# A change to a kernel

A Trainium2 kernel in Tile for eight cores. Each change is traced through the code before it is run; then its result is given, and at the end why.

## The inputs

From the reference program:

~~~python
kernel_name = 'mk_prb_d1_jaxref_r8_c0c512'
~~~

The reference program's inputs, by name, type and shape, before any split over the cores:

~~~text
L0_attn_hidden_states: bfloat16 [2, 512, 512]
L0_attn_qkv_w: bfloat16 [12288, 512]
L0_attn_out_w: bfloat16 [512, 4096]
L0_attn_gate_w: bfloat16 [4096, 512]
L0_attn_norm_w: bfloat16 [4096]
L0_ffn_W_base: bfloat16 [512, 512]
L0_ffn_b_base: bfloat16 [512]
L0_ffn_W_router: bfloat16 [8, 512]
L0_ffn_A: bfloat16 [8, 16, 512]
L0_ffn_B: bfloat16 [8, 512, 16]
~~~

## The kernel

This version passes the check below.

~~~python
import ml_dtypes
import numpy as np
from contextlib import ExitStack
import concourse.bass as bass
from concourse import mybir
F32 = mybir.dt.float32
BF16 = mybir.dt.bfloat16
AF = mybir.ActivationFunctionType
ALU = mybir.AluOpType
GROUPS = [list(range(8))]
ALL = ("core_a", "core_b", "hbm")
PIECES = [
    (0, (0, 1, 2, 3), 0, 512),
    (1, (0,), 0, 512),
    (1, (1,), 0, 512),
    (1, (2,), 0, 512),
    (1, (3,), 0, 256),
    (1, (3,), 256, 512),
]
def input_shard_spec():
    return {
        "L0_attn_qkv_w": (ALL, None),
        "L0_attn_gate_w": (ALL, None),
        "L0_attn_out_w": (None, ALL),
        "L0_attn_norm_w": (ALL,),
    }
def _slopes():
    h = np.arange(32, dtype=np.float64) + 1.0
    base = 1.0 / 2.0 ** (8.0 / 32)
    factor = 1.0 - 1 / (31 + 1e-05) + 1e-05
    return (base**h) * factor
def _tables():
    sl = _slopes().reshape(8, 1, 4, 1)
    t = np.arange(128)
    d = (t[None, :] - t[:, None])[None, :, None, :]
    dm = (np.exp(-sl * np.maximum(d, 0)) * (d >= 0)).reshape(8, 128, 512)
    qd = np.broadcast_to(np.exp(-sl * (t + 1.0)), (8, 128, 4, 128)).reshape(8, 128, 512)
    kd = np.exp(-sl[..., 0] * (127.0 - t)[None, :, None])
    kl = np.concatenate([kd, np.broadcast_to(np.exp(-sl[..., 0] * 128.0), (8, 128, 4))], axis=2)
    hi = kl.astype(ml_dtypes.bfloat16)
    lo = kl - hi.astype(np.float64)
    return np.concatenate([dm, qd, hi.astype(np.float64), lo], axis=2).astype(ml_dtypes.bfloat16)
def kernel(tc, ins, outs):
    nc = tc.nc
    x = ins["L0_attn_hidden_states"]
    qkv_w, gate_w = ins["L0_attn_qkv_w"], ins["L0_attn_gate_w"]
    out_w, norm_w = ins["L0_attn_out_w"], ins["L0_attn_norm_w"]
    W_base, b_base = ins["L0_ffn_W_base"], ins["L0_ffn_b_base"]
    W_router, A, B = ins["L0_ffn_W_router"], ins["L0_ffn_A"], ins["L0_ffn_B"]
    out = outs[0]
    table_dram = nc.inline_tensor(_tables(), name="table")
    rp = np.arange(128) % 16
    sel_np = np.zeros((128, 4, 128), ml_dtypes.bfloat16)
    for c in range(4):
        sel_np[np.arange(128), c, 16 * c + rp] = 1.0
        sel_np[np.arange(128), c, 64 + 16 * c + rp] = 1.0
    sel_dram = nc.inline_tensor(sel_np.reshape(128, 512), name="selmat")
    with ExitStack() as ctx:
        cst = ctx.enter_context(tc.tile_pool(name="cst", bufs=1))
        wk = ctx.enter_context(tc.tile_pool(name="wk", bufs=2))
        ps = ctx.enter_context(
            tc.tile_pool(name="ps", bufs=2, space=bass.MemoryType.PSUM)
        )
        dr = ctx.enter_context(tc.tile_pool(name="dr", bufs=1, space=bass.MemoryType.DRAM))
        ctx.enter_context(tc.manual_schedule())
        BUFS = {"proj": 3, "sc": 2, "at": 2, "misc": 1}
        def psum(shape, dt, tag, name):
            return ps.tile(shape, dt, name=name, tag=tag, bufs=BUFS[tag])
        xt = [cst.tile([128, 512], BF16, name=f"xt{i}") for i in range(4)]
        xt2 = [cst.tile([128, 2, 512], BF16, name=f"xu{i}") for i in range(2)]
        W = cst.tile([128, 4, 4, 384], BF16, name="W")
        gT = cst.tile([128, 4, 512], BF16, name="gT")
        owT = cst.tile([128, 4, 512], BF16, name="owT")
        wbT = cst.tile([128, 4, 512], BF16, name="wbT")
        AT = cst.tile([128, 4, 144], BF16, name="AT")
        TQ = cst.tile([128, 1040], BF16, name="TQ")
        kl = cst.tile([128, 8], F32, name="kl")
        nc.sync.dma_start(out=xt[0][:], in_=x[0, 0:128, :])
        tiny = cst.tile([128, 1], F32, name="tiny")
        warm = cst.tile([128, 512], BF16, name="warm")
        nc.vector.memset(tiny[:], 0.0)
        nc.vector.memset(warm[:], 1.0)
        for j in range(1, 4):
            nc.scalar.dma_start(out=xt[j][:], in_=x[0, 128 * j : 128 * j + 128, :])
        nc.scalar.activation(tiny[:], tiny[:], AF.Silu)
        pid = nc.sync.partition_id()
        for h in range(4):
            nc.sync.dma_start_transpose(W[:, :, h], qkv_w[384 * h : 384 * h + 384, :])
        xo = cst.tile([128, 512], BF16, name="xo")
        sel = cst.tile([128, 4, 128], BF16, name="sel")
        nw = cst.tile([128, 4], BF16, name="nw")
        bb = cst.tile([128, 512], BF16, name="bb")
        wr = cst.tile([16, 512], BF16, name="wr")
        bn = cst.tile([128, 4, 8, 16], BF16, name="bn")
        BT = cst.tile([128, 4, 128], BF16, name="BT")
        def own_loads():
            for b in range(2):
                nc.sync.dma_start(
                    out=xo[64 * b : 64 * b + 64, :],
                    in_=x[b].rearrange("(j s p) c -> s j p c", j=4, s=8)[
                        bass.ds(pid, 1)
                    ].rearrange("s j p c -> (s j) p c"),
                )
        def mid_loads():
            for i in range(2):
                nc.sync.dma_start(
                    out=xt2[i][:],
                    in_=x[1, 256 * i : 256 * i + 256, :].rearrange("(t p) c -> p t c", p=128),
                )
            nc.sync.dma_start(
                out=TQ[:], in_=table_dram[bass.ds(pid, 1)].rearrange("o p c -> (o p) c")
            )
            own_loads()
            with nc.allow_non_contiguous_dma(reason="small"):
                nc.sync.dma_start(out=nw[:], in_=norm_w[:].rearrange("(h p) -> p h", p=128))
            nc.sync.dma_start_transpose(gT[:], gate_w[:, :])
            nc.sync.dma_start_transpose(owT[:], out_w[:, :])
        def bn_loads():
            with nc.allow_non_contiguous_dma(reason="small"):
                for ob in range(4):
                    nc.gpsimd.dma_start(
                        out=bn[:, ob],
                        in_=B[:, 128 * ob : 128 * ob + 128, :].rearrange("e p r -> p e r"),
                    )
        def late_loads():
            nc.gpsimd.memset(wr[:], 0.0)
            nc.sync.dma_start(out=wr[0:8, :], in_=W_router[:, :])
            nc.sync.dma_start(
                out=sel[:], in_=sel_dram[:, :].rearrange("p (a m) -> p a m", a=4)
            )
            with nc.allow_non_contiguous_dma(reason="small"):
                nc.sync.dma_start(
                    out=bb[:],
                    in_=b_base[:].rearrange("(o c) -> o c", o=1).broadcast_to([128, 512]),
                )
            nc.sync.dma_start_transpose(AT[:, :, 0:128], A[:, :, :].rearrange("e r d -> (e r) d"))
            nc.sync.dma_start_transpose(AT[:, :, 128:144], wr[:])
            nc.sync.dma_start_transpose(wbT[:], W_base[:, :])
            nc.sync.dma_start_transpose(BT[:], bn[:].rearrange("p o e r -> p (o e r)"))
        ident = cst.tile([128, 128], BF16, name="ident")
        nc.gpsimd.affine_select(
            out=ident[:], in_=warm[:, 0:128], pattern=[[-1, 128]],
            compare_op=ALU.is_equal, fill=0.0, base=0, channel_multiplier=1,
        )
        mhalf = cst.tile([128, 1], F32, name="mhalf")
        nc.vector.memset(mhalf[:], -0.5)
        pwm = psum([128, 512], F32, "misc", "pwarm")
        NW = 8
        for i in range(NW):
            nc.tensor.matmul(
                pwm[:], warm[:, 0:128], warm[:], start=(i == 0), stop=(i == NW - 1)
            )
        xnT = [cst.tile([128, 4, 512], BF16, name=f"xnT{b}") for b in range(2)]
        xoT = cst.tile([128, 4, 128], BF16, name="xoT")
        def ln_stats(t):
            st = wk.tile([128, 6], F32, name="st", bufs=9)
            mv = wk.tile([128, 2], F32, name="mv", bufs=9)
            nc.vector.bn_stats(st[:], t)
            nc.vector.bn_aggr(mv[:], st[:])
            return mv
        def ln_rstd(mv):
            rs = wk.tile([128, 1], F32, name="rs", bufs=9)
            ve = wk.tile([128, 1], F32, name="ve", bufs=9)
            nc.vector.tensor_scalar(ve[:], mv[:, 1:2], 1e-5, None, op0=ALU.add)
            nc.gpsimd.tensor_tensor(rs[:], ve[:], mhalf[:], op=ALU.pow)
            return mv, rs
        def ln_norm(t, mr):
            mv, rs = mr
            xn = wk.tile([128, 512], BF16, name="xn", bufs=9)
            nc.vector.tensor_scalar(
                xn[:], t, mv[:, 0:1], rs[:], op0=ALU.subtract, op1=ALU.mult
            )
            return xn
        def transp(xn, t):
            for a in range(2):
                pt = psum([128, 2, 128], BF16, "sc", "pt")
                for k in range(2):
                    c = 128 * (2 * a + k)
                    nc.tensor.transpose(pt[:, k], xn[:, c : c + 128], ident[:])
                nc.scalar.copy(xnT[0][:, 2 * a : 2 * a + 2, t : t + 128], pt[:])
        q, v, s_ = {}, {}, {}
        tg = [cst.tile([128, 4, 512], F32, name=f"tg{b}") for b in range(2)]
        def proj_T(b, lhs, dest, func, scale):
            p = psum([128, 512], F32, "proj", "pp")
            for k in range(4):
                nc.tensor.matmul(
                    p[:], lhs(k), xnT[b][:, k], start=(k == 0), stop=(k == 3)
                )
            nc.scalar.activation(dest, p[:], func, scale=scale)
        def proj_v(b, j):
            p = psum([128, 4, 128], F32, "proj", "pv")
            for k in range(4):
                nc.tensor.matmul(
                    p[:], xnT[b][:, k, 128 * j : 128 * j + 128],
                    W[:, k, :, 256:384],
                    start=(k == 0), stop=(k == 3),
                )
            r = cst.tile([128, 4, 128], BF16, name=f"v{b}{j}")
            nc.scalar.activation(r[:], p[:], AF.Silu)
            v[b, j] = r
        KT = {
            (b, i): cst.tile([128, 4, 2, 128], BF16, name=f"K{b}{i}")
            for b in range(2) for i in range(2)
        }
        def kk(b, h, t):
            return KT[b, h // 2][:, t, h % 2]
        def silu_qk(b, h, o, p):
            if o == 0:
                q[b, h] = cst.tile([128, 512], BF16, name=f"q{b}{h}")
                nc.scalar.activation(q[b, h][:], p[:], AF.Silu)
            else:
                nc.scalar.activation(
                    KT[b, h // 2][:, :, h % 2], p[:].rearrange("p (a c) -> p a c", a=4), AF.Silu
                )
        def half_mm(p, h, o, t, w):
            for k in range(4):
                nc.tensor.matmul(
                    p, W[:, k, h, o : o + 128], xnT[0][:, k, t : t + w],
                    start=(k == 0), stop=(k == 3),
                )
        def half_out(p, h, o, c):
            if o == 0:
                if c == 0:
                    q[0, h] = cst.tile([128, 512], BF16, name=f"q0{h}")
                nc.scalar.activation(q[0, h][:, 256 * c : 256 * c + 256], p[:], AF.Silu)
            else:
                nc.scalar.activation(
                    KT[0, h // 2][:, 2 * c : 2 * c + 2, h % 2],
                    p[:].rearrange("p (a c) -> p a c", a=2), AF.Silu,
                )
        def proj_half(h, o, c):
            p = psum([128, 256], F32, "proj", "ph")
            half_mm(p[:], h, o, 256 * c, 256)
            half_out(p, h, o, c)
        def v_head(p, j, h):
            for k in range(4):
                nc.tensor.matmul(
                    p[:, h], xnT[0][:, k, 128 * j : 128 * j + 128], W[:, k, h, 256:384],
                    start=(k == 0), stop=(k == 3),
                )
        def proj_qk(b, h, o):
            p = psum([128, 512], F32, "proj", "pp")
            for k in range(4):
                nc.tensor.matmul(
                    p[:], W[:, k, h, o : o + 128], xnT[b][:, k], start=(k == 0), stop=(k == 3)
                )
            silu_qk(b, h, o, p)
        def proj_q(b, h):
            proj_qk(b, h, 0)
            q_dec(b, h)
        def proj_k(b, h):
            proj_qk(b, h, 128)
        def proj_g(b, h):
            proj_T(
                b, lambda k: gT[:, k, 128 * h : 128 * h + 128], tg[b][:, h], AF.Tanh, 0.5
            )
        ps_ = {}
        def score(b, h, hold=False):
            p = psum([128, 4, 128], F32, "sc", "psc")
            for t in range(4):
                nc.tensor.matmul(
                    p[:, t], kk(b, h, t), q[b, h][:, 128 * t : 128 * t + 128],
                    start=True, stop=True,
                )
            ps_[b, h] = p
            if not hold:
                mask(b, h)
        def mask(b, h):
            p = ps_[b, h]
            s = wk.tile([128, 4, 128], BF16, name="s", bufs=8)
            nc.vector.tensor_tensor(
                s[:], p[:],
                TQ[:, 128 * h : 128 * h + 128]
                .rearrange("p (o c) -> p o c", o=1)
                .broadcast_to([128, 4, 128]),
                op=ALU.mult,
            )
            s_[b, h] = s
        kt, vd, qd, KV = {}, {}, {}, {}
        def k_tok(b, i):
            kt[b, i] = cst.tile([128, 6, 128], BF16, name=f"kt{b}{i}")
            nc.sync.dma_start_transpose(
                kt[b, i][:], KT[b, i][:, 0:3].rearrange("p t h c -> p (t h c)")
            )
        def q_dec(b, h):
            qd[b, h] = cst.tile([128, 3, 128], BF16, name=f"qd{b}{h}")
            nc.gpsimd.tensor_tensor(
                qd[b, h][:],
                q[b, h][:, 128:512].rearrange("p (t c) -> p t c", t=3),
                TQ[:, 512 + 128 * h : 640 + 128 * h]
                .rearrange("p (o c) -> p o c", o=1)
                .broadcast_to([128, 3, 128]),
                op=ALU.mult,
            )
        def v_dec(b, j, eng="dve"):
            vd[b, j] = cst.tile([128, 4, 128], BF16, name=f"vd{b}{j}")
            if eng == "pool":
                nc.gpsimd.tensor_tensor(
                    vd[b, j][:], v[b, j][:],
                    kl[:, 0:4].rearrange("p (h o) -> p h o", o=1).broadcast_to([128, 4, 128]),
                    op=ALU.mult,
                )
                return
            for h in range(4):
                nc.vector.tensor_scalar(
                    vd[b, j][:, h], v[b, j][:, h], kl[:, h : h + 1], None, op0=ALU.mult
                )
        def state(b, j, tag="at"):
            p = psum([128, 4, 128], F32, tag, "pkv")
            for h in range(4):
                nc.tensor.matmul(
                    p[:, h], kt[b, h // 2][:, 2 * j + h % 2], vd[b, j][:, h],
                    start=True, stop=True,
                )
            KV[b, j] = cst.tile([128, 4, 128], BF16, name=f"KV{b}{j}")
            if j == 0:
                nc.scalar.copy(KV[b, j][:], p[:])
                return
            for h in range(4):
                nc.vector.scalar_tensor_tensor(
                    KV[b, j][:, h], KV[b, j - 1][:, h], kl[:, 4 + h : 5 + h], p[:, h],
                    op0=ALU.mult, op1=ALU.add,
                )
        y, sq, pa_ = {}, {}, {}
        def av(b, i, tag="at", hs=(0, 1, 2, 3)):
            n = len(hs)
            pa = psum([128, n, 128], F32, tag, "pa")
            for h in hs:
                ops = [(v[b, i][:, h], s_[b, h][:, i])]
                if i:
                    ops.append((KV[b, i - 1][:, h], qd[b, h][:, i - 1]))
                for m, (lt, rh) in enumerate(ops):
                    nc.tensor.matmul(
                        pa[:, h - hs[0]], lt, rh, start=(m == 0), stop=(m == len(ops) - 1)
                    )
            if hs[0] == 0:
                y[b, i] = wk.tile([128, 4, 128], BF16, name="y", bufs=4)
                sq[b, i] = wk.tile([128, 4, 128], BF16, name="sq", bufs=4)
            hr = slice(hs[0], hs[0] + n)
            nc.vector.scalar_tensor_tensor(
                y[b, i][:, hr], tg[b][:, hr, 128 * i : 128 * i + 128], 1.0, pa[:],
                op0=ALU.add, op1=ALU.mult,
            )
            pa_[b, i, hs[0]] = pa, hr
        pq_ = {}
        def square(b, i, h0=0):
            pa, hr = pa_[b, i, h0]
            nc.scalar.activation(sq[b, i][:, hr], pa[:], AF.Square)
        sa = {}
        def sumh(b, i):
            hf = wk.tile([128, 2, 128], BF16, name="hf", bufs=4)
            nc.vector.tensor_tensor(hf[:], sq[b, i][:, 0:2], sq[b, i][:, 2:4], op=ALU.add)
            sa[b, i] = hf
        def ssq(b, i):
            if i == 0:
                pq_[b] = psum([128, 4], F32, "misc", "pq")
            src = sa.get((b, i))
            n = 4 if src is None else 2
            if src is None:
                src = sq[b, i]
            for h in range(n):
                nc.tensor.matmul(
                    pq_[b][:, i : i + 1], src[:, h], warm[:, 0:1],
                    start=(h == 0), stop=(h == n - 1),
                )
        ow2 = cst.tile([128, 4, 512], BF16, name="ow2")
        nwf = cst.tile([128, 4], F32, name="nwf")
        def prep_ow():
            nc.vector.tensor_scalar(nwf[:], nw[:], 32.0, None, op0=ALU.mult)
            for h in range(4):
                nc.vector.tensor_scalar(
                    ow2[:, h], owT[:, h], nwf[:, h : h + 1], None, op0=ALU.mult
                )
        NE = range(len(PIECES))
        SH = [[128, len(js), hi - lo] for _, js, lo, hi in PIECES]
        po = [cst.tile(SH[e], BF16, name=f"po{e}") for e in NE]
        rc = [None] + [cst.tile([128, 8, 64], BF16, name=f"rc{e}") for e in (1, 2)]
        rc += [cst.tile(SH[e], BF16, name=f"rc{e}") for e in (3, 4, 5)]
        rd = cst.tile([64, 512], BF16, name="rd")
        ev = [
            cst.tile([128, n, 512], BF16, name=f"ev{i}") for i, n in enumerate((4, 2, 1, 1))
        ]
        zs = cst.tile([128, 4], F32, name="zs")
        zr = cst.tile([64, 8], F32, name="zr")
        def outproj(b, j, c0=0, c1=512, tag="proj", eng="act"):
            for e, (pb, js, lo, hi) in enumerate(PIECES):
                if pb == b and j in js and lo <= c0 and c1 <= hi:
                    break
            p = psum([128, c1 - c0], F32, tag, "po")
            for h in range(4):
                nc.tensor.matmul(
                    p[:], y[b, j][:, h], ow2[:, h, c0:c1], start=(h == 0), stop=(h == 3)
                )
            dst = po[e][:, js.index(j), c0 - lo : c1 - lo]
            if eng == "act":
                nc.scalar.copy(dst, p[:])
            else:
                nc.vector.tensor_copy(dst, p[:])
        base = cst.tile([128, 512], F32, name="base")
        F = {}
        io8 = wk.tile([128, 8], F32, name="io8")
        nc.gpsimd.iota(
            io8[:], pattern=[[1, 8]], base=0, channel_multiplier=0,
            allow_small_or_imprecise_dtypes=True,
        )
        F["io8"] = io8
        def xb_load():
            xb = wk.tile([128, 512], F32, name="xb")
            nc.gpsimd.tensor_tensor(xb[:], xo[:], bb[:], op=ALU.add)
            F["xb"] = xb
        def ffn_b():
            ph = psum([128, 136], F32, "proj", "phl")
            for k in range(4):
                nc.tensor.matmul(ph[:], xoT[:, k], AT[:, k, 0:136], start=(k == 0), stop=(k == 3))
            lg = wk.tile([128, 8], F32, name="lg")
            hh = wk.tile([128, 128], F32, name="hh")
            nc.vector.tensor_copy(lg[:], ph[:, 128:136])
            nc.vector.tensor_copy(hh[:], ph[:, 0:128])
            mx = wk.tile([128, 8], F32, name="mx")
            ix = wk.tile([128, 8], mybir.dt.uint32, name="ix")
            nc.vector.max(out=mx[:], in_=lg[:])
            nc.vector.max_index(out=ix[:], in_max=mx[:], in_values=lg[:])
            ixf = wk.tile([128, 2], F32, name="ixf")
            nc.vector.tensor_copy(ixf[:], ix[:, 0:2])
            df = wk.tile([128, 1], F32, name="df")
            nc.vector.tensor_tensor(df[:], mx[:, 0:1], mx[:, 1:2], op=ALU.subtract)
            th = wk.tile([128, 1], F32, name="th")
            nc.scalar.activation(th[:], df[:], AF.Tanh, scale=0.5)
            F.update(th=th, hh=hh, ixf=ixf)
        def ffn_c():
            w12 = wk.tile([128, 2], F32, name="w12")
            nc.vector.tensor_scalar(w12[:, 0:1], F["th"][:], 1.0, None, op0=ALU.add)
            nc.vector.tensor_scalar(
                w12[:, 1:2], F["th"][:], -1.0, 1.0, op0=ALU.mult, op1=ALU.add
            )
            cb = wk.tile([128, 2, 8], F32, name="cb")
            for i in range(2):
                nc.vector.tensor_scalar(
                    cb[:, i], F["io8"][:], F["ixf"][:, i : i + 1], w12[:, i : i + 1],
                    op0=ALU.is_equal, op1=ALU.mult,
                )
            cmb = wk.tile([128, 8], F32, name="cmb")
            nc.vector.tensor_tensor(cmb[:], cb[:, 0], cb[:, 1], op=ALU.add)
            hw = wk.tile([128, 8, 16], BF16, name="hw")
            nc.vector.tensor_tensor(
                hw[:], F["hh"][:].rearrange("p (e r) -> p e r", e=8),
                cmb[:].rearrange("p (e o) -> p e o", o=1).broadcast_to([128, 8, 16]),
                op=ALU.mult,
            )
            F["hw"] = hw
        def ffn_d():
            pw = psum([128, 128], BF16, "proj", "pw")
            nc.tensor.transpose(pw[:], F["hw"][:].rearrange("p e r -> p (e r)"), ident[:])
            hwT = wk.tile([128, 128], BF16, name="hwT")
            nc.vector.tensor_copy(hwT[:], pw[:])
            F["hwT"] = hwT
        def ffn_e():
            hwT = F["hwT"]
            pf = psum([128, 512], F32, "proj", "pf")
            for k in range(4):
                nc.tensor.matmul(pf[:], xoT[:, k], wbT[:, k], start=(k == 0), stop=False)
            nc.tensor.matmul(pf[:], hwT[:], BT[:].rearrange("p o c -> p (o c)"), start=False, stop=True)
            nc.vector.tensor_tensor(base[:], pf[:], F["xb"][:], op=ALU.add)
        rr = cst.tile([64, 1], F32, name="rr")
        EPS8 = 4096 * 1e-5 / 8
        def z_send():
            nc.vector.tensor_scalar(zs[:], pq_[0][:], EPS8, None, op0=ALU.add)
            s = SEMS.pop(0)
            inc = cc.remote_dma_broadcast_einops(
                zr[:], zs[:], remote_sem=s,
                rearrange="R (S p) j -> S (j p) R", sizes={"p": 16},
            )
            cc.wait_inc(s, inc, acquire=[zr[:]])
        def z_finish():
            ms = wk.tile([64, 1], F32, name="ms")
            nc.vector.tensor_reduce(ms[:], zr[:], axis=mybir.AxisListType.X, op=ALU.add)
            nc.gpsimd.tensor_tensor(rr[:], ms[:], mhalf[0:64, :], op=ALU.pow)
        zy = cst.tile([128, 2, 8], F32, name="zy")
        zyr = cst.tile([128, 2, 8], F32, name="zyr")
        rry = cst.tile([128, 2], F32, name="rry")
        by = cst.tile([128, 2, 64], F32, name="by")
        ry = {e: cst.tile([128, 64], BF16, name=f"ry{e}") for e in (1, 2)}
        def zy_send():
            nc.vector.tensor_scalar(
                zy[:],
                pq_[1][:, 0:2].rearrange("p (j o) -> p j o", o=1).broadcast_to([128, 2, 8]),
                EPS8, None, op0=ALU.add,
            )
            s = SEMS.pop(0)
            inc = 0
            for j in range(2):
                inc += cc.remote_dma_broadcast_einops(
                    zyr[:, j], zy[:, j], remote_sem=s,
                    rearrange="R (S p) c -> S (c p) R", sizes={"p": 16},
                )
            return s, inc, [zyr[:]]
        def zy_finish():
            ms = wk.tile([128, 2], F32, name="msy")
            nc.vector.tensor_reduce(ms[:], zyr[:], axis=mybir.AxisListType.X, op=ALU.add)
            nc.gpsimd.tensor_tensor(rry[:], ms[:], mhalf[:].broadcast_to([128, 2]), op=ALU.pow)
        def reduce_y(e):
            acc = wk.tile([128, 64], F32, name="acc")
            nc.vector.tensor_reduce(
                acc[:], rc[e][:].rearrange("p r f -> p f r"), axis=mybir.AxisListType.X, op=ALU.add
            )
            nc.vector.scalar_tensor_tensor(
                ry[e][:], acc[:], rry[:, e - 1 : e], by[:, e - 1], op0=ALU.mult, op1=ALU.add
            )
        def gather_y(e, first=None):
            s, inc = first or (SEMS.pop(0), 0)
            inc += cc.remote_dma_broadcast_einops(
                ev[1][:, e - 1].rearrange("p (c f) -> p c f", c=8), ry[e][:], remote_sem=s,
                repeat="R (c p) f -> S (R p) c f", sizes={"p": 16},
            )
            if e == 1:
                return s, inc
            cc.wait_inc(s, inc, acquire=[ev[1][:]])
        zx = cst.tile([128, 2, 4], F32, name="zx")
        zxr = cst.tile([128, 8], F32, name="zxr")
        rrx = cst.tile([128, 1], F32, name="rrx")
        XR = {3: slice(0, 64), 4: slice(64, 128), 5: slice(64, 128)}
        bxt = [cst.tile([128, n, 128 // n], F32, name=f"bx{n}") for n in (1, 2)]
        bx = {3: bxt[0][:, 0], 4: bxt[1][:, 0], 5: bxt[1][:, 1]}
        rx = {
            e: cst.tile([128, (PIECES[e][3] - PIECES[e][2]) // 4], BF16, name=f"rx{e}")
            for e in (3, 4, 5)
        }
        bd = [
            dr.tile([8, 16, 64], F32, name="bd0"), dr.tile([8, 16, 64], F32, name="bd1"),
            dr.tile([4, 16, 128], F32, name="bd2"), dr.tile([4, 16, 2, 64], F32, name="bd3"),
        ]
        def base_rows():
            for j in range(4):
                row = base[64 + 16 * j : 80 + 16 * j, :]
                if j < 3:
                    n = 8 if j < 2 else 4
                    d, r = bd[j][:].rearrange("c p f -> p c f"), row.rearrange("p (c f) -> p c f", c=n)
                else:
                    d = bd[j][:].rearrange("c p n f -> p n c f")
                    r = row.rearrange("p (n c f) -> p n c f", n=2, c=4)
                nc.sync.dma_start(out=d, in_=r)
            for j in range(2):
                nc.sync.dma_start(out=by[:, j], in_=bd[j][:].rearrange("c p f -> (c p) f"))
            nc.sync.dma_start(out=bxt[0][0:64, 0], in_=bd[2][:].rearrange("c p f -> (c p) f"))
            nc.sync.dma_start(out=bxt[1][64:128], in_=bd[3][:].rearrange("c p n f -> (c p) n f"))
        def zx_send(j):
            nc.vector.tensor_scalar(
                zx[:, j], pq_[1][:, 2 + j : 3 + j].broadcast_to([128, 4]),
                EPS8, None, op0=ALU.add,
            )
            s = SEMS.pop(0)
            o = slice(64 * j, 64 * j + 64)
            inc = cc.remote_dma_broadcast_einops(
                zxr[o, :], zx[:, j], remote_sem=s,
                rearrange="R (S p) c -> S (c p) R", sizes={"p": 16},
            )
            cc.wait_inc(s, inc, acquire=[zxr[o, :]])
        msx = cst.tile([128, 1], F32, name="msx")
        def zx_sum(j):
            o = slice(64 * j, 64 * j + 64)
            nc.vector.tensor_reduce(msx[o, :], zxr[o, :], axis=mybir.AxisListType.X, op=ALU.add)
        def zx_pow(j):
            o = slice(64 * j, 64 * j + 64)
            nc.gpsimd.tensor_tensor(rrx[o, :], msx[o, :], mhalf[o, :], op=ALU.pow)
        def reduce_x(e, tag):
            b, js, c0, c1 = PIECES[e]
            w = (c1 - c0) // 4
            pr = psum([128, w], F32, tag, "prx")
            for c in range(4):
                nc.tensor.matmul(
                    pr[:], sel[:, c], rc[e][:, 0, w * c : w * c + w],
                    start=(c == 0), stop=(c == 3),
                )
            o = XR[e]
            nc.vector.scalar_tensor_tensor(
                rx[e][o, :], pr[o, :], rrx[o, :], bx[e][o], op0=ALU.mult, op1=ALU.add
            )
        def gather_x(e, first=None):
            b, js, c0, c1 = PIECES[e]
            s, inc = first or (SEMS.pop(0), 0)
            inc += cc.remote_dma_broadcast_einops(
                ev[2 if e == 3 else 3][:, 0, c0:c1].rearrange("p (c f) -> p c f", c=4),
                rx[e][XR[e], :], remote_sem=s,
                repeat="R (c p) f -> S (R p) c f", sizes={"p": 16},
            )
            if e == 4:
                return s, inc
            i = 2 if e == 3 else 3
            cc.wait_inc(s, inc, acquire=[ev[i][:]])
        def a2a(e, first=None):
            s, inc, got = first or (SEMS.pop(0), 0, [])
            if e < 3:
                inc += cc.remote_dma_broadcast_einops(
                    rc[e][:], po[e][:, 0].rearrange("p (c f) -> p c f", c=8), remote_sem=s,
                    rearrange="R (S p) c f -> S (c p) R f", sizes={"p": 16},
                )
            else:
                inc += cc.remote_dma_broadcast_einops(
                    rc[e][:], po[e][:], remote_sem=s,
                    rearrange="R (S p) j c -> S (R p) j c", sizes={"p": 16},
                )
            cc.wait_inc(s, inc, acquire=got + [rc[e][:]])
        res0 = cst.tile([64, 512], BF16, name="res0")
        def scatter0():
            s = SEMS.pop(0)
            inc = cc.remote_dma_broadcast_einops(
                rd[:], po[0][:], remote_sem=s, op=ALU.add,
                reduce="R (S p) j c -> S (j p) c", sizes={"p": 16},
            )
            cc.wait_inc(s, inc, acquire=[rd[:]], acquire_for_writing=[po[0][:]])
        def reduce0():
            nc.vector.scalar_tensor_tensor(
                res0[:], rd[:], rr[:], base[0:64, :], op0=ALU.mult, op1=ALU.add
            )
        def gather0():
            s = SEMS.pop(0)
            inc = cc.remote_dma_broadcast_einops(
                ev[0][:], res0[:], remote_sem=s,
                repeat="R (j p) c -> S (R p) j c", sizes={"p": 16},
            )
            cc.wait_inc(s, inc, acquire=[ev[0][:]])
            store(0)
        def store(i, eng=None):
            b, t0, t1 = ((0, 0, 512), (1, 0, 256), (1, 256, 384), (1, 384, 512))[i]
            (eng or nc.sync).dma_start(
                out=out[b, t0:t1, :].rearrange("(j q) c -> q j c", q=128), in_=ev[i][:]
            )
        mv = [ln_stats(xt[0][:])]
        rs0 = ln_rstd(mv[0])
        mv.append(ln_stats(xt[1][:]))
        transp(ln_norm(xt[0][:], rs0), 0)
        rs1 = ln_rstd(mv[1])
        pv = [psum([128, 4, 128], F32, "at", "pv") for _ in range(2)]
        p0 = [psum([128, 256], F32, "proj", "ph") for _ in range(2)]
        def first(j, ks):
            t = slice(128 * j, 128 * j + 128)
            for k in ks:
                for o in (0, 128):
                    nc.tensor.matmul(
                        p0[o // 128][:, t], W[:, k, 0, o : o + 128], xnT[0][:, k, t],
                        start=(k == 0), stop=(k == 3),
                    )
                nc.tensor.matmul(
                    pv[j][:, 0], xnT[0][:, k, t], W[:, k, 0, 256:384],
                    start=(k == 0), stop=(k == 3),
                )
        first(0, (0, 1))
        transp(ln_norm(xt[1][:], rs1), 128)
        first(0, (2, 3))
        rs23 = []
        for j in (2, 3):
            mv.append(ln_stats(xt[j][:]))
            rs23.append(ln_rstd(mv[j]))
        for j in (2, 3):
            nc.sync.dma_start_transpose(
                xnT[0][:, :, 128 * j : 128 * j + 128], ln_norm(xt[j][:], rs23[j - 2])[:]
            )
        mid_loads()
        first(1, range(4))
        for o in (0, 128):
            half_out(p0[o // 128], 0, o, 0)
        for h in range(1, 4):
            proj_half(h, 0, 0)
            proj_half(h, 128, 0)
            for j in range(2):
                v_head(pv[j], j, h)
        for j in range(2):
            v[0, j] = cst.tile([128, 4, 128], BF16, name=f"v0{j}")
            nc.scalar.activation(v[0, j][:], pv[j][:], AF.Silu)
        XB = [xt2[0][:, 0], xt2[0][:, 1], xt2[1][:, 0], xt2[1][:, 1]]
        mst = [wk.tile([128, 6], F32, name="st", bufs=9) for _ in XB]
        mmv = [wk.tile([128, 2], F32, name="mv", bufs=9) for _ in XB]
        m, bxn = {}, {}
        def b1_stage(i, a):
            if a == 0:
                nc.vector.bn_stats(mst[i][:], XB[i])
            elif a == 1:
                nc.vector.bn_aggr(mmv[i][:], mst[i][:])
            elif a == 2:
                m[i] = ln_rstd(mmv[i])
            else:
                bxn[i] = ln_norm(XB[i], m[i])
        def b1_transp(i):
            nc.sync.dma_start_transpose(xnT[1][:, :, 128 * i : 128 * i + 128], bxn[i][:])
        def b1_stages(*st):
            for i, a in st:
                b1_stage(i, a)
        b1_stages((0, 0), (1, 0))
        nc.vector.tensor_tensor(kl[:], TQ[:, 1024:1032], TQ[:, 1032:1040], op=ALU.add)
        b1_stages((0, 1), (1, 1), (0, 2), (1, 2))
        for j in range(2):
            v_dec(0, j, "pool")
        b1_stages((2, 0), (3, 0))
        proj_half(0, 0, 1)
        proj_half(0, 128, 1)
        b1_stages((2, 1), (0, 3), (3, 1), (1, 3), (2, 2), (3, 2))
        proj_half(1, 0, 1)
        proj_half(1, 128, 1)
        score(0, 0)
        proj_half(2, 0, 1)
        proj_half(2, 128, 1)
        score(0, 1)
        b1_stages((2, 3), (3, 3))
        k_tok(0, 0)
        proj_half(3, 0, 1)
        proj_half(3, 128, 1)
        k_tok(0, 1)
        for i in range(4):
            b1_transp(i)
        proj_v(0, 2)
        for h in range(4):
            q_dec(0, h)
        proj_g(0, 0)
        score(0, 2)
        proj_g(0, 1)
        score(0, 3)
        prep_ow()
        v_dec(0, 2)
        bn_loads()
        proj_g(0, 2)
        state(0, 0)
        proj_g(0, 3)
        av(0, 0)
        av(0, 1)
        state(0, 1, "sc")
        mo = ln_rstd(ln_stats(xo[:]))
        late_loads()
        xb_load()
        proj_v(0, 3)
        state(0, 2, "sc")
        nc.sync.dma_start_transpose(xoT[:], ln_norm(xo[:], mo)[:])
        square(0, 0)
        square(0, 1)
        outproj(0, 0)
        outproj(0, 1)
        sumh(0, 0)
        sumh(0, 1)
        proj_k(1, 0)
        proj_k(1, 1)
        ssq(0, 0)
        ssq(0, 1)
        k_tok(1, 0)
        av(0, 2)
        square(0, 2)
        proj_k(1, 2)
        av(0, 3)
        square(0, 3)
        proj_k(1, 3)
        k_tok(1, 1)
        sumh(0, 2)
        outproj(0, 2)
        ssq(0, 2)
        sumh(0, 3)
        proj_q(1, 0)
        outproj(0, 3)
        ssq(0, 3)
        proj_q(1, 1)
        score(1, 0)
        seen = cst.tile([1, 8], BF16, name="seen")
        for i, t in enumerate((wbT, BT, xoT, AT, owT, xnT[1], kt[0, 1], kt[1, 1])):
            nc.gpsimd.tensor_copy(seen[:, i : i + 1], t[0:1, 0, 0:1])
        with tc.collective(
            replica_groups=GROUPS, shared_outs=[rd[:], zr[:]], shared_ins=[po[0][:]], sems=2
        ) as cc:
            SEMS = list(cc.sems)
            z_send()
            scatter0()
            proj_q(1, 2)
            score(1, 1)
            proj_q(1, 3)
            ffn_b()
            score(1, 2, True)
            ffn_c()
            proj_v(1, 0)
            v_dec(1, 0)
            score(1, 3, True)
            proj_v(1, 1)
            ffn_d()
            mask(1, 2)
            mask(1, 3)
            z_finish()
            v_dec(1, 1)
            ffn_e()
            state(1, 0)
            proj_v(1, 2)
            v_dec(1, 2)
            proj_g(1, 0)
            proj_g(1, 1)
        with tc.collective(
            replica_groups=GROUPS,
            shared_outs=[t[:] for t in rc[1:] + ev + [zxr, zyr]],
            sems=11,
        ) as cc:
            SEMS = list(cc.sems)
            reduce0()
            gather0()
            base_rows()
            state(1, 1)
            proj_g(1, 2)
            state(1, 2)
            proj_g(1, 3)
            av(1, 0)
            av(1, 1)
            square(1, 0)
            square(1, 1)
            proj_v(1, 3)
            outproj(1, 0)
            sumh(1, 0)
            ssq(1, 0)
            ssq(1, 1)
            a2a(1, zy_send())
            av(1, 2)
            square(1, 2)
            zy_finish()
            outproj(1, 1)
            a2a(2)
            av(1, 3, "sc", (0, 1))
            square(1, 3, 0)
            ssq(1, 2)
            zx_send(0)
            av(1, 3, "sc", (2, 3))
            square(1, 3, 2)
            reduce_y(1)
            outproj(1, 2, 0, 256)
            outproj(1, 2, 256, 512)
            zx_sum(0)
            a2a(3)
            ssq(1, 3)
            zx_send(1)
            g = gather_y(1)
            zx_pow(0)
            reduce_y(2)
            outproj(1, 3, 0, 256)
            a2a(4)
            outproj(1, 3, 256, 512)
            zx_sum(1)
            a2a(5)
            zx_pow(1)
            gather_y(2, g)
            store(1, nc.scalar)
            reduce_x(3, "sc")
            gather_x(3)
            store(2)
            reduce_x(4, "sc")
            g = gather_x(4)
            reduce_x(5, "at")
            gather_x(5, g)
            store(3, nc.scalar)
~~~

## The check

Each version is built for the chip and then run in the instruction-level simulator with its race detector on. The run must end, and the outputs must be finite and agree with the reference within bounds. A version can fail by a data race, a semaphore race, a deadlock, NaN or inf, wrong values, a read of memory that it has not written, or a refusal by the build. The simulator fills memory that was never written with NaN and refuses most reads of bytes that still belong to an earlier tile. Tile gives a tile its slot at its first write; tiles of one tag take their slots in the order in which the code first writes them, while other ready work may be reordered; a deadlock over slots is found when the kernel is built.

## Change 1, to the kernel above

~~~diff
--- before.py
+++ after.py
@@ -83,9 +83,9 @@
         for j in range(1, 4):
             nc.scalar.dma_start(out=xt[j][:], in_=x[0, 128 * j : 128 * j + 128, :])
         nc.scalar.activation(tiny[:], tiny[:], AF.Silu)
-        pid = nc.sync.partition_id()
         for h in range(4):
             nc.sync.dma_start_transpose(W[:, :, h], qkv_w[384 * h : 384 * h + 384, :])
+        pid = nc.sync.partition_id()
         xo = cst.tile([128, 512], BF16, name="xo")
         sel = cst.tile([128, 4, 128], BF16, name="sel")
         nw = cst.tile([128, 4], BF16, name="nw")
@@ -160,9 +160,9 @@
             return mv
         def ln_rstd(mv):
             rs = wk.tile([128, 1], F32, name="rs", bufs=9)
-            ve = wk.tile([128, 1], F32, name="ve", bufs=9)
-            nc.vector.tensor_scalar(ve[:], mv[:, 1:2], 1e-5, None, op0=ALU.add)
-            nc.gpsimd.tensor_tensor(rs[:], ve[:], mhalf[:], op=ALU.pow)
+            nc.gpsimd.tensor_scalar(
+                rs[:], mv[:, 1:2], 1e-5, -0.5, op0=ALU.add, op1=ALU.pow
+            )
             return mv, rs
         def ln_norm(t, mr):
             mv, rs = mr
@@ -554,7 +554,9 @@
                 zxr[o, :], zx[:, j], remote_sem=s,
                 rearrange="R (S p) c -> S (c p) R", sizes={"p": 16},
             )
-            cc.wait_inc(s, inc, acquire=[zxr[o, :]])
+            if j:
+                cc.wait_inc(s, inc, acquire=[zxr[o, :]])
+            return s, inc, [zxr[o, :]]
         msx = cst.tile([128, 1], F32, name="msx")
         def zx_sum(j):
             o = slice(64 * j, 64 * j + 64)
@@ -816,9 +818,9 @@
             a2a(2)
             av(1, 3, "sc", (0, 1))
             square(1, 3, 0)
+            av(1, 3, "sc", (2, 3))
             ssq(1, 2)
             zx_send(0)
-            av(1, 3, "sc", (2, 3))
             square(1, 3, 2)
             reduce_y(1)
             outproj(1, 2, 0, 256)
~~~

### Trace

1. The diff, hunk by hunk.
   - `pid = nc.sync.partition_id()` moves below the four `dma_start_transpose(W[:, :, h], ...)` calls on the sync queue.
   - `ln_rstd` loses tile `ve` (tag `ve`, 9 slots). One GpSimd `tensor_scalar` takes `mv[:, 1:2]`, adds 1e-5 and raises to -0.5 into `rs` [128,1] F32.
   - `zx_send(j)` calls `cc.wait_inc` only when `j` is non-zero, and now returns `s, inc, [zxr[o, :]]`.
   - `av(1, 3, "sc", (2, 3))` moves ahead of `ssq(1, 2)` and `zx_send(0)`. Buffers: PSUM tags `sc` and `misc`, tiles `y`, `sq`, `zx`, `zxr`.

2. Hunk 1. Does any use of `pid` come before its new place? The uses are `bass.ds(pid, 1)` in `own_loads` and in the `TQ` load of `mid_loads`. `mid_loads()` is called much later and is what calls `own_loads()`. The `W` transposes use constant rows 384*h, so nothing between the two places needs `pid`. Closed.

3. Hunk 2. Is the new GpSimd operand legal, and is the value the same? `mv` is a `wk` tile and `mmv` likewise, so both are SBUF; the PSUM ban on GpSimd is not touched. The immediates are 1e-5 and -0.5, giving (var + 1e-5)^(-0.5), which is what `ve` followed by `pow` with `mhalf` gave. `pow` on this engine was already used in that function. Column 1 of `mv` is written by `bn_aggr` on VectorE before the read, a dependency that Tile's tracking covers. `mhalf` is still written and still read by `z_finish`, `zy_finish` and `zx_pow`. No other line names `ve`. Closed.

4. Hunk 4, PSUM slots. `sc` has two slots. `av(1,3,"sc",(0,1))` takes one; its readers are the VectorE op into `y` and `square(1, 3, 0)`, both already written. The (2,3) call takes the other, and its reader `square(1, 3, 2)` follows later. No other `sc` tile is first written in between: `ssq(1, 2)` writes column 2 of `pq_[1]`, tag `misc`, allocated at `i == 0`. The next `sc` tile is `reduce_x(3, "sc")`, after both readers. Is `sq[1, 2]` ready for `ssq(1, 2)`? `square(1, 2)` stands earlier. `y[1, 3]` and `sq[1, 3]` are created by the first call, with `hs[0] == 0`. No slot cycle; closed.

5. Semaphore count in the second collective, `sems=11`. Pops in order: `gather0`, `zy_send`, `a2a(2)`, `zx_send(0)`, `a2a(3)`, `zx_send(1)`, `gather_y(1)`, `a2a(4)`, `a2a(5)`, `gather_x(3)`, `gather_x(4)`. That is 11; `a2a(1, ...)`, `gather_y(2, g)` and `gather_x(5, g)` reuse a returned one. The list does not run out.

6. Hunk 3, j = 0. `o` is `slice(0, 64)`. The remote broadcast writes `zxr[0:64, :]` on every core and increments `s`. `if j:` is false, so `cc.wait_inc(s, inc, acquire=[zxr[o, :]])` is skipped. Does a caller take the return value and wait later? The call is the bare line `zx_send(0)`; the tuple is dropped. `a2a(3)` is called without `first`, so it executes `SEMS.pop(0), 0, []`, a fresh semaphore, and acquires only `rc[3]`. The fourth semaphore is never waited on.

7. Who reads those bytes? `zx_sum(0)` runs `tensor_reduce(msx[o, :], zxr[o, :], ...)` over partitions 0 to 63. Could another wait order it? `zx_send(1)` waits on its own semaphore, acquires `zxr[64:128]`, and comes after `zx_sum(0)` in the code. `a2a(3)` also follows `zx_sum(0)`. The earlier waits in `a2a(1, zy_send())` and `a2a(2)` cover other transfers: `zyr`, `rc[1]`, `rc[2]`. The Trainium skill's DMA page says that the full completion increment is what shows that data has landed, and that two DMAs are not ordered by sharing a queue. Writes from the seven other cores therefore have no edge to this read.

8. j = 1: `if j:` is true, the wait remains, and `zx_sum(1)` is ordered. The loss is confined to j = 0.

9. Consequence: `msx[0:64]` feeds `rrx[0:64]` through `zx_pow(0)`, then `reduce_x(3)` scales `rx[3]`. If the read comes before the writes it is a read of memory that has not been written; if later, the values may be right. The missing order is present on either schedule.

10. Hunks 1, 2 and 4 close. The certain fault is the unordered pair on `zxr[0:64, :]`: remote writes from `zx_send(0)` against the VectorE read in `zx_sum(0)`. Whether the read meets unlanded bytes depends on timing, and a builder refusal for the unawaited semaphore cannot be shown from the printed lines. A data race report is the expected first failure.

Verdict before the run: it fails with a data race (chance of passing: 3 in 100).

### Result

The version was refused by the build.

~~~text
AssertionError: tensor_scalar on nc.gpsimd: op0=add and op1=pow must each be one of bypass, add, subtract, mult, max, min, is_equal, is_gt, is_ge, is_le, is_lt, the Pool engine's TENSOR_SCALAR op set (neuron-cc: NCC_IXCG966 "Instruction engine check failed (Pool)"; a bit-vector op pair is a Vector-engine-only form there, NCC_IBIR766). not_equal and the bit-vector ops run on nc.vector.tensor_scalar; divide, pow, mod and abs_max on neither engine's tensor_scalar
~~~

## Trying a fix

The message refuses a tensor_scalar on nc.gpsimd with op0=add and op1=pow: Pool's listed set has add but no pow, and VectorE's tensor_scalar has none either. Only the fused call in `ln_rstd` has this pair; its second op, brought in by the change, is the fault. The kernel's other pow calls are tensor_tensor. A repair can put add in tensor_scalar and pow in tensor_tensor with `mhalf`; both can stay on Pool, in `rs`, without `ve`. Steps 6 and 7 hold for a second fault: `zx_send(0)` announces no count and drops its tuple before `zx_sum(0)`. Handing that tuple to `a2a(3)` makes its wait acquire `zxr[0:64]` and `rc[3]`, provided `zx_sum(0)` follows. Then ten semaphores are popped, not eleven.

~~~diff
--- before.py
+++ after.py
@@ -161,7 +161,6 @@
         def ln_rstd(mv):
             rs = wk.tile([128, 1], F32, name="rs", bufs=9)
-            nc.gpsimd.tensor_scalar(
-                rs[:], mv[:, 1:2], 1e-5, -0.5, op0=ALU.add, op1=ALU.pow
-            )
+            nc.gpsimd.tensor_scalar(rs[:], mv[:, 1:2], 1e-5, None, op0=ALU.add)
+            nc.gpsimd.tensor_tensor(rs[:], rs[:], mhalf[:], op=ALU.pow)
             return mv, rs
         def ln_norm(t, mr):
@@ -792,5 +791,5 @@
             replica_groups=GROUPS,
             shared_outs=[t[:] for t in rc[1:] + ev + [zxr, zyr]],
-            sems=11,
+            sems=10,
         ) as cc:
             SEMS = list(cc.sems)
@@ -821,11 +820,11 @@
             av(1, 3, "sc", (2, 3))
             ssq(1, 2)
-            zx_send(0)
+            zx0 = zx_send(0)
             square(1, 3, 2)
             reduce_y(1)
             outproj(1, 2, 0, 256)
             outproj(1, 2, 256, 512)
+            a2a(3, zx0)
             zx_sum(0)
-            a2a(3)
             ssq(1, 3)
             zx_send(1)
~~~

The add is in Pool's printed list and tensor_tensor pow already passed in this kernel. Both touch the same partitions, and Tile orders the second after the first. One wait now covers both transfers, as `a2a(1, zy_send())` already does, before `zx_sum(0)` reads. The new risks are the in-place pow on `rs`, the count of ten semaphores, and `zx_sum(0)` holding VectorE until `a2a(3)` lands; no send of that transfer needs it, so no cycle is seen. Chance of passing: 85 in 100.

The patched version passed the check.

The run confirms both mends together; neither was tested alone, and the patched version was not run on a chip. The patch cures the faults. It gives up the single Pool instruction, and `zx_sum(0)`, with the VectorE work behind it, now also waits for the data of `a2a(3)`, an order its read does not need. An unconditional `cc.wait_inc` in `zx_send`, with the eleven semaphores, would have been the other place to mend.

## Why change 1 failed

The deciding rule comes from the build's message: an op is legal or not for an engine in a given instruction form, so both ops of a Pool `tensor_scalar` have to be in that form's own set. Before the change the power was taken in another form, `nc.gpsimd.tensor_tensor(rs[:], ve[:], mhalf[:], op=ALU.pow)`, and that form is what protected these lines.

On a chip. The build refuses this version, so no program exists and nothing reaches a chip.

The trace in hindsight. Step 3 went wrong. It closed operand legality with "`pow` on this engine was already used in that function", without asking in which instruction. In the printed kernel every `ALU.pow` sits in a Pool `tensor_tensor` with `mhalf`, and no `tensor_scalar` has one. That pattern was the sign that the fused form had no precedent and needed its own check. Memory space and value were checked, the op set was not.

Step 10 repeated the error by saying that hunk 2 closes, and ranked a race first although a build refusal comes before any simulation.

The second fault, found in steps 6 and 7, follows from the code: here no `cc.wait_inc` declares the remote count for `zxr[0:64]`, and nothing else in the code makes the read in `zx_sum(0)` wait for that count. No run showed it, since the build refused the version first. The patched version declares the count in `a2a(3, zx0)`, ahead of `zx_sum(0)`.

To carry over. When a change moves an op to another engine or into another instruction form, as fusing two elementwise steps into one `tensor_scalar` does, check each op against that engine's op set for that form; `pow` accepted in a Pool `tensor_tensor` says nothing about Pool `tensor_scalar`.
